# A change to a kernel

A Trainium2 kernel in Tile for eight cores. Each change is traced through the code before it is run; then its result is given, and at the end why.

## The reference

~~~python
import numpy as np
import jax
import jax.numpy as jnp
def _softmax(x, axis=-1):
    return jax.nn.softmax(x, axis=axis)
def _gelu(x):
    return jax.nn.gelu(x, approximate=True)
def _silu(x):
    return jax.nn.silu(x)
def _sigmoid(x):
    return jax.nn.sigmoid(x)
def _layernorm(x, axis=-1, eps=1e-05):
    m = jnp.mean(x, axis=axis, keepdims=True)
    v = jnp.var(x, axis=axis, keepdims=True)
    return (x - m) / jnp.sqrt(v + eps)
def _scatter_add(tgt, idx, src, axis=0):
    return tgt.at[idx].add(src)
def _segment_sum(src, seg, n):
    return jax.ops.segment_sum(src, seg, n)
kernel_name = 'mk_flamingo_gated_d1_seqx_r4_717db2'
def setup_float32(seed: int=0):
    np.random.seed(seed)
    _w = jnp.asarray
    def _rec_inputs():
        import jax
        import jax.numpy as jnp
        _rk = jax.random.key(0)
        x = -0.0002928 + 1 * jax.random.normal(jax.random.fold_in(_rk, 1), (4, 1024, 256), jnp.float32)
        _lenS = 1024 - jax.random.randint(jax.random.fold_in(_rk, 7), (4,), 0, max(1, 1024 // 4) + 1, jnp.int32)
        _lenS2 = 64 - jax.random.randint(jax.random.fold_in(_rk, 8), (4,), 0, max(1, 64 // 4) + 1, jnp.int32)
        _ctx_1024P = jax.random.normal(jax.random.fold_in(_rk, 11), (4, 16, 256), jnp.float32)
        _ctx_1024c = jax.random.dirichlet(jax.random.fold_in(_rk, 511), 0.3 * jnp.ones((16,), jnp.float32), (4, 64))
        _ctx_1024t = jnp.einsum('bsk,bkd->bsd', _ctx_1024c, _ctx_1024P)
        _ctx_1024t = _ctx_1024t * jax.lax.rsqrt(jnp.mean(jnp.square(_ctx_1024t)) + 1e-12) * 0.953939
        ctx_1024 = -1.39393e-06 + 0.999914 * (_ctx_1024t + 0.3 * jax.random.normal(jax.random.fold_in(_rk, 611), (4, 64, 256), jnp.float32))
        _g = jax.random.normal(jax.random.fold_in(_rk, 9001), (2, 1), jnp.float32)
        _g = jnp.sign(_g) * jnp.maximum(jnp.abs(_g), 1.0) + (_g == 0) * 1.0
        g_xattn = _g[0]
        g_ffn = _g[1]
        return (x, ctx_1024, g_xattn, g_ffn)
    x, ctx_1024, g_xattn, g_ffn = _rec_inputs()
    def _L0_xattn_setup():
        import jax, jax.numpy as jnp
        import numpy as np
        B, L, D_MODEL = (2, 512, 256)
        N_HEADS, D_K = (16, 64)
        key = jax.random.key(0)
        ks = jax.random.split(key, 8)
        std = float(np.sqrt(2.0 / (D_MODEL + D_K)))
        std_p = float(np.sqrt(1.0 / (N_HEADS * D_K)))
        return {'q': jax.random.normal(ks[0], (B, L, D_MODEL), jnp.float32), 'k': jax.random.normal(ks[1], (B, L, D_MODEL), jnp.float32), 'v': jax.random.normal(ks[2], (B, L, D_MODEL), jnp.float32), 'w_qs': jax.random.normal(ks[3], (N_HEADS, D_MODEL, D_K), jnp.float32) * std, 'w_ks': jax.random.normal(ks[4], (N_HEADS, D_MODEL, D_K), jnp.float32) * std, 'w_vs': jax.random.normal(ks[5], (N_HEADS, D_MODEL, D_K), jnp.float32) * std, 'w_proj': jax.random.normal(ks[6], (D_MODEL, N_HEADS * D_K), jnp.float32) * std_p, 'b_proj': jnp.zeros((D_MODEL,), jnp.float32)}
    _L0_xattn_all = _L0_xattn_setup()
    _L0_xattn_in = {k: v for k, v in _L0_xattn_all.items() if k in ('w_qs', 'w_ks', 'w_vs', 'w_proj', 'b_proj')}
    del _L0_xattn_all
    def _L0_ffn_setup():
        import jax, jax.numpy as jnp
        import numpy as np
        K = 2
        key = jax.random.key(0)
        k1, k2, k3, k4 = jax.random.split(key, 4)
        B, S, D, E, F = (2, 256, 256, 8, 1024)
        x = jax.random.normal(k1, (B, S, D), dtype=jnp.float32)
        gate_w = jax.random.normal(k2, (E, D), dtype=jnp.float32) * (1.0 / np.sqrt(D))
        w1 = jax.random.normal(k3, (E, D, F), dtype=jnp.float32) * (1.0 / np.sqrt(D))
        w2 = jax.random.normal(k4, (E, F, D), dtype=jnp.float32) * (1.0 / np.sqrt(F))
        return {'x': x, 'gate_w': gate_w, 'w1': w1, 'w2': w2}
    _L0_ffn_all = _L0_ffn_setup()
    _L0_ffn_in = {k: v for k, v in _L0_ffn_all.items() if k in ('gate_w', 'w1', 'w2')}
    del _L0_ffn_all
    return {'x': x, 'ctx_1024': ctx_1024, 'g_xattn': g_xattn, 'g_ffn': g_ffn, 'L0_xattn_w_qs': _L0_xattn_in['w_qs'], 'L0_xattn_w_ks': _L0_xattn_in['w_ks'], 'L0_xattn_w_vs': _L0_xattn_in['w_vs'], 'L0_xattn_w_proj': _L0_xattn_in['w_proj'], 'L0_xattn_b_proj': _L0_xattn_in['b_proj'], 'L0_ffn_gate_w': _L0_ffn_in['gate_w'], 'L0_ffn_w1': _L0_ffn_in['w1'], 'L0_ffn_w2': _L0_ffn_in['w2']}
def reference_float32(x, ctx_1024, g_xattn, g_ffn, L0_xattn_w_qs, L0_xattn_w_ks, L0_xattn_w_vs, L0_xattn_w_proj, L0_xattn_b_proj, L0_ffn_gate_w, L0_ffn_w1, L0_ffn_w2):
    import jax
    import jax.numpy as jnp
    def _L0_xattn_ref(q, k, v, w_qs, w_ks, w_vs, w_proj, b_proj):
        import jax, jax.numpy as jnp
        import numpy as np
        B, L, D_MODEL = (2, 512, 256)
        N_HEADS, D_K = (16, 64)
        qh = jnp.einsum('bld,hdk->hblk', q, w_qs)
        kh = jnp.einsum('bld,hdk->hblk', k, w_ks)
        vh = jnp.einsum('bld,hdk->hblk', v, w_vs)
        attn = jax.nn.softmax(jnp.einsum('hblk,hbmk->hblm', qh, kh), axis=-1)
        out = jnp.einsum('hblm,hbmk->hblk', attn, vh) * qh
        out = out.transpose(1, 2, 0, 3).reshape(q.shape[0], q.shape[1], -1)
        return out @ w_proj.T + b_proj
    def _L0_ffn_ref(x, gate_w, w1, w2):
        import jax, jax.numpy as jnp
        import numpy as np
        K = 2
        D = x.shape[-1]
        xt = x.reshape(-1, D)
        T = xt.shape[0]
        E = gate_w.shape[0]
        logits = jnp.einsum('td,ed->te', xt, gate_w)
        w_topk, sel = jax.lax.top_k(logits, K)
        w_topk = jax.nn.softmax(w_topk.astype(jnp.float32), axis=-1).astype(x.dtype)
        combine = jnp.zeros((T, E), dtype=x.dtype)
        combine = combine.at[jnp.arange(T)[:, None], sel].add(w_topk)
        h = jax.nn.silu(jnp.einsum('td,edf->tef', xt, w1))
        y = jnp.einsum('tef,efd->ted', h, w2)
        out = jnp.einsum('ted,te->td', y, combine)
        return out.reshape(x.shape)
    x = x + jnp.tanh(g_xattn[0]) * _L0_xattn_ref(_layernorm(x, axis=-1), ctx_1024, ctx_1024, L0_xattn_w_qs, L0_xattn_w_ks, L0_xattn_w_vs, L0_xattn_w_proj, L0_xattn_b_proj)
    x = x + jnp.tanh(g_ffn[0]) * _L0_ffn_ref(_layernorm(x, axis=-1), L0_ffn_gate_w, L0_ffn_w1, L0_ffn_w2)
    return x
_drawn_inputs = setup_float32
def setup_float32(seed=0):
    import zlib
    import numpy as np
    out = dict(_drawn_inputs(seed))
    spreads = {'L0_xattn_b_proj': (0.0, 0.1)}
    factors = {}
    for name, (base, spread) in spreads.items():
        noise = np.random.default_rng([zlib.crc32(name.encode()), seed]).standard_normal(out[name].shape)
        drawn = base * np.exp(spread * noise) if base else spread * noise
        out[name] = jnp.asarray(drawn.astype(out[name].dtype))
    for name, factor in factors.items():
        out[name] = (out[name] * factor).astype(out[name].dtype)
    return out
def setup_inputs():
    return {k: jnp.asarray(v).astype(jnp.bfloat16) for k, v in setup_float32(0).items()}
def reference(**inputs):
    out = reference_float32(**{k: v.astype(jnp.float32) for k, v in inputs.items()})
    return jax.tree.map(lambda v: v.astype(jnp.bfloat16), out)
~~~

## The kernel

This version passes the check below. Parts that the changes do not touch are left out, as marked.

~~~python
from concourse import bass, mybir
from concourse.libnrt import ArmIdentity
from concourse.replica_groups import get_dma_mask_from_physical
F32 = mybir.dt.float32
F16 = mybir.dt.float16
BF16 = mybir.dt.bfloat16
ACT = mybir.ActivationFunctionType
ALU = mybir.AluOpType
AX = mybir.AxisListType
PS = bass.MemoryType.PSUM
I32 = mybir.dt.int32
U32 = mybir.dt.uint32
NT = 4
CAP = 96
def input_shard_spec():
    return {
        "x": (("core_a", "core_b"), "hbm", None),
        "ctx_1024": (("core_a", "core_b"), None, None),
    }
def kernel(tc, ins, outs):
    nc = tc.nc
    x, ctx = ins["x"], ins["ctx_1024"]
# ... lines 23 to 26 left out
    with (
        tc.tile_pool(name="const", bufs=1) as cp,
        tc.tile_pool(name="act", bufs=1) as ap,
        tc.tile_pool(name="work", bufs=2) as wp_,
        tc.tile_pool(name="moe", bufs=2) as mo,
        tc.tile_pool(name="psum", bufs=1, space=PS, reuse_waits="tile") as ps,
    ):
        at_scope = tc.tile_pool(name="attn", bufs=1)
        at = at_scope.__enter__()
        def bank(shape, dtype, name, tag):
            return ps.tile(shape, dtype, name=name, tag=tag, bufs={"a": 2, "b": 2, "c": 1, "v": 2, "r": 1}[tag])
        def after(inst, earlier):
            tc.add_manual_dep(inst.ins, earlier.ins.name, mybir.DependencyInfo(mybir.DependencyClass.NoSync, mybir.DependencyReason.DATA),
                              reason="issue order")
        nc.scalar.preload_act_table_set("natural_log_exp_and_others")
        xs = cp.tile([128, NT, 256], BF16, name="xs")
# ... lines 43 to 45 left out
        cs = at.tile([64, 256], BF16, name="cs")
        nc.scalar.dma_start(out=cs[:], in_=ctx[:, :, :].rearrange("b m d -> (b m) d"))
        gx = cp.tile([128, 2], BF16, name="gx")
        nc.gpsimd.dma_start(out=gx[:, 0:1], in_=ins["g_xattn"][:].rearrange("(o d) -> o d", o=1).broadcast_to([128, 1]))
        nc.gpsimd.dma_start(out=gx[:, 1:2], in_=ins["g_ffn"][:].rearrange("(o d) -> o d", o=1).broadcast_to([128, 1]))
        wq_s = at.tile([128, 2, 1024], BF16, name="wq_s")
        wk_s = at.tile([128, 2, 1024], BF16, name="wk_s")
# ... lines 53 to 57 left out
        wv_s = at.tile([128, 2, 16, 64], BF16, name="wv_s")
        for c in range(2):
            nc.sync.dma_start(out=wv_s[:, c], in_=wv[:, c * 128:(c + 1) * 128, :].rearrange("h p k -> p h k"))
        wpT = at.tile([128, 8, 256], BF16, name="wpT")
        nc.sync.dma_start(out=wpT[:], in_=wp[:, :], transpose=True)
        w1_s = cp.tile([128, 8, 2, 1024], BF16, name="w1_s")
        w2_s = cp.tile([128, 8, 8, 256], BF16, name="w2_s")
# ... lines 65 to 67 left out
        warm = cp.tile([128, 512], BF16, name="warm")
        nc.vector.memset(warm[:], 0.0)
        idf = cp.tile([128, 128], F16, name="idf")
# ... lines 71 to 73 left out
        idb = cp.tile([128, 128], BF16, name="idb")
        nc.gpsimd.tensor_copy(idb[:], idf[:])
        epst = cp.tile([128, 1], F32, name="epst")
        nc.vector.memset(epst[:], 1e-5)
        kbd = at.tile([128, 8, 128], F16, name="kbd")
        nc.vector.memset(kbd[:], 0.0)
        vbd = at.tile([128, 8, 128], F16, name="vbd")
        nc.vector.memset(vbd[:], 0.0)
        mx = at.tile([128, NT, 128], BF16, name="mx")
        nc.vector.memset(mx[:], 0.0)
        bp_s = at.tile([128, 256], BF16, name="bp_s")
        nc.gpsimd.dma_start(out=bp_s[:], in_=bp[:].rearrange("(o d) -> o d", o=1).broadcast_to([128, 256]))
        gw_s = cp.tile([8, 256], BF16, name="gw_s")
        nc.gpsimd.dma_start(out=gw_s[:], in_=gw[:, :])
        nind = at.tile([128, 8, 2, 64], BF16, name="nind")
# ... lines 89 to 91 left out
        ones_bd = cp.tile([128, 128], F16, name="ones_bd")
# ... lines 93 to 95 left out
        ones_f = cp.tile([128, 128], F16, name="ones_f")
        nc.gpsimd.memset(ones_f[:], 1.0)
        ust = cp.tile([128, 128], F16, name="ust")
        nc.gpsimd.affine_select(out=ust[:], in_=ones_f[:], compare_op=ALU.is_gt, fill=0.0,
                                base=0, pattern=[[1, 128]], channel_multiplier=-1)
        io_i = cp.tile([128, CAP], I32, name="io_i")
        nc.gpsimd.iota(io_i[:], pattern=[[1, CAP]], base=1, channel_multiplier=0)
        io1 = cp.tile([128, CAP], F16, name="io1")
        nc.gpsimd.tensor_copy(io1[:], io_i[:])
        ip_i = cp.tile([128, 1], I32, name="ip_i")
        nc.gpsimd.iota(ip_i[:], pattern=[[0, 1]], base=1, channel_multiplier=1)
        sid = cp.tile([128, 1], F32, name="sid")
        nc.gpsimd.tensor_copy(sid[:], ip_i[:])
        ie_i = cp.tile([128, 2, 2, 8], I32, name="ie_i")
        nc.gpsimd.iota(ie_i[:], pattern=[[0, 2], [0, 2], [1, 8]], base=0, channel_multiplier=0)
        ioe = cp.tile([128, 2, 2, 8], F32, name="ioe")
        nc.gpsimd.tensor_copy(ioe[:], ie_i[:])
        eo_i = cp.tile([128, 2, 8], I32, name="eo_i")
        nc.gpsimd.iota(eo_i[:], pattern=[[0, 2], [CAP, 8]], base=-1, channel_multiplier=0)
        eoff = cp.tile([128, 2, 8], F32, name="eoff")
        nc.gpsimd.tensor_copy(eoff[:], eo_i[:])
        mhalf = cp.tile([128, 2], F32, name="mhalf")
        nc.gpsimd.memset(mhalf[:], -0.5)
        mone = cp.tile([128, 2], F32, name="mone")
        nc.gpsimd.memset(mone[:], -1.0)
        euler = cp.tile([128, 2], F32, name="euler")
        nc.gpsimd.memset(euler[:], 2.718281828459045)
        xn = at.tile([128, NT, 256], F16, name="xn")
        st1 = ap.tile([128, NT, 6], F32, name="st1")
        mv1 = ap.tile([128, NT, 2], F32, name="mv1")
        rs1 = ap.tile([128, NT], F32, name="rs1")
        def act_rstd(mv, rs, g):
            sl = slice(2 * g, 2 * g + 2)
            lv = wp_.tile([128, 2], F32, name="lv")
            nc.scalar.activation(lv[:], mv[:, sl, 1], ACT.Ln, bias=epst[:])
            nc.scalar.activation(rs[:, sl], lv[:], ACT.Exp, scale=-0.5)
# ... lines 132 to 139 left out
        tga = cp.tile([128, 2], F32, name="tga")
# ... lines 141 to 144 left out
        tg = cp.tile([128, 2], F32, name="tg")
        nc.vector.tensor_scalar(tg[:], tga[:], -2.0, 1.0, op0=ALU.mult, op1=ALU.add)
        bg = at.tile([128, 256], F32, name="bg")
        nc.gpsimd.tensor_scalar(bg[:], bp_s[:], tg[:, 0:1], None, op0=ALU.mult)
        xsb = at.tile([128, NT, 256], F32, name="xsb")
        for t in range(NT):
            nc.gpsimd.tensor_tensor(xsb[:, t, :], xs[:, t, :], bg[:], op=ALU.add)
        xnT = at.tile([128, 2, 512], F16, name="xnT")
        ctT = at.tile([128, 2, 128], BF16, name="ctT")
        gT = cp.tile([128, 2, 8], F16, name="gT")
        qT = at.tile([128, 8, 512], F16, name="qT")
        mxT = at.tile([128, 512], BF16, name="mxT")
        ao = at.tile([128, 8, 512], F16, name="ao")
        x1 = ap.tile([128, NT, 256], F16, name="x1")
        xn2 = ap.tile([128, NT, 256], F16, name="xn2")
        st2 = ap.tile([128, NT, 6], F32, name="st2")
        mv2 = ap.tile([128, NT, 2], F32, name="mv2")
        rs2 = ap.tile([128, NT], F32, name="rs2")
        lg = ap.tile([128, NT, 8], F32, name="lg")
        v8 = ap.tile([128, NT, 8], F32, name="v8")
        ix8 = ap.tile([128, NT, 8], U32, name="ix8")
        mk = ap.tile([128, NT, 2, 8], F32, name="mk")
        mskp = ap.tile([128, 2, 3, 8], F16, name="mskp")
        nc.gpsimd.memset(mskp[:], 0.0)
        cw = ap.tile([128, NT, 8], F32, name="cw")
        sidx = ap.tile([128, 2, 2], I32, name="sidx")
        swt = ap.tile([128, 2, 2], F32, name="swt")
        cnt = ap.tile([128, 2, 8], F32, name="cnt")
        rk = ap.tile([128, NT, 8], F32, name="rk")
        def transpose_xn(g):
            px = bank([128, 2, 256], F16, "px", "rv"[g])
            for c in range(2):
                for t in range(2):
                    nc.tensor.transpose(px[:, c, t * 128:(t + 1) * 128], xn[:, 2 * g + t, c * 128:(c + 1) * 128], idf[:])
            (nc.scalar.copy if g else nc.vector.tensor_copy)(xnT[:, :, g * 256:(g + 1) * 256], px[:])
        def keys(hf):
            pk = bank([128, 4, 64], F32, "pk", "c")
            for j in range(4):
                for c in range(2):
                    nc.tensor.matmul(pk[:, j, :], wk_s[:, c, (hf * 4 + j) * 128:(hf * 4 + j + 1) * 128], ctT[:, c, 0:64],
                                     start=(c == 0), stop=(c == 1))
            copy = nc.scalar.copy if hf else nc.vector.tensor_copy
            copy(kbd[0:64, hf * 4:hf * 4 + 4, 0:64], pk[0:64])
            copy(kbd[64:128, hf * 4:hf * 4 + 4, 64:128], pk[64:128])
        def queries(g, j0, eng=None, tag="v"):
            if True:
                pq = bank([128, 2, 256], F32, "pq", tag)
                for j in range(2):
                    for c in range(2):
                        nc.tensor.matmul(pq[:, j, :], wq_s[:, c, (j0 + j) * 128:(j0 + j + 1) * 128],
                                         xnT[:, c, g * 256:(g + 1) * 256], start=(c == 0), stop=(c == 1))
                (eng.tensor_copy if eng else nc.scalar.copy)(qT[:, j0:j0 + 2, g * 256:(g + 1) * 256], pq[:])
        s1s, pms = {}, {}
        def s1_pe(hf, t, tag="a"):
            s1 = s1s[hf, t] = bank([128, 4, 128], F32, "s1", tag)
            for j in range(4):
                nc.tensor.matmul(s1[:, j, :], qT[:, hf * 4 + j, t * 128:(t + 1) * 128], kbd[:, hf * 4 + j, :],
                                 start=True, stop=True)
        def max_dve(hf, t):
            nc.vector.tensor_reduce(mx[:, t, hf * 8:hf * 8 + 8], s1s[hf, t][:].rearrange("p j (h m) -> p (j h) m", h=2),
                                    axis=AX.X, op=ALU.max)
        def mx_pe(g):
            pm = pms[g] = bank([128, 2, 128], BF16, "pm", "a")
            for t in range(2):
                nc.tensor.transpose(pm[:, t, :], mx[:, 2 * g + t, :], idb[:])
        def mx_dve(g):
            nc.vector.tensor_copy(mxT[:, g * 256:(g + 1) * 256], pms[g][:].rearrange("p t m -> p (t m)"))
        exps, avs, lns, rcs, qss = {}, {}, {}, {}, {}
        def s2_pe(g, j0):
            tk = slice(g * 256, (g + 1) * 256)
            s2 = exps[g, j0] = bank([128, 2, 256], F32, "s2", "b")
            for j in range(2):
                nc.tensor.matmul(s2[:, j, :], kbd[:, j0 + j, :], qT[:, j0 + j, tk], start=(j == 0), stop=False,
                                 skip_group_check=True)
        def s2_max_pe(g, j0):
            for j in range(2):
                nc.tensor.matmul(exps[g, j0][:, j, :], nind[:, j0 + j].rearrange("p a m -> p (a m)"),
                                 mxT[:, g * 256:(g + 1) * 256], start=False, stop=True, skip_group_check=True)
        def exp_act(g, j0):
            pT = wp_.tile([128, 2, 256], F16, name="pT", bufs=5)
            nc.scalar.activation(pT[:], exps[g, j0][:], ACT.Exp)
            exps[g, j0] = pT
        def sm_pe(g, j0, tag="c"):
            pT = exps[g, j0]
            sm = lns[g, j0] = bank([128, 2, 256], F32, "sm", tag)
            nc.tensor.matmul(sm[:].rearrange("p j m -> p (j m)"), ones_bd[:], pT[:].rearrange("p j m -> p (j m)"),
                             start=True, stop=True)
        def av_pe(g, j0):
            pT = exps[g, j0]
            av = avs[g, j0] = bank([128, 2, 256], F32, "av", "a" if (g and j0 % 4) or (g, j0) == (0, 6) else "v")
            for j in range(2):
                nc.tensor.matmul(av[:, j, :], vbd[:, j0 + j, :], pT[:, j, :], start=True, stop=True)
        def ln_act(g, j0):
            ls = wp_.tile([128, 2, 256], F32, name="ls", bufs=3)
            nc.scalar.activation(ls[:], lns[g, j0][:], ACT.Ln)
            lns[g, j0] = ls
        def rc_act(g, j0):
            rc = rcs[g, j0] = wp_.tile([128, 2, 256], F16, name="rc", bufs=4)
            nc.scalar.activation(rc[:], lns[g, j0][:], ACT.Exp, scale=-1.0)
        def qs_mul(g, j0, eng):
            qs = qss[g, j0] = wp_.tile([128, 2, 256], F16, name="qs", bufs=4)
            eng.tensor_tensor(qs[:], rcs[g, j0][:], qT[:, j0:j0 + 2, g * 256:(g + 1) * 256], op=ALU.mult)
        def ao_dve(g, j0, *js):
            tk = slice(g * 256, (g + 1) * 256)
            if not js:
                nc.vector.tensor_tensor(ao[:, j0:j0 + 2, tk], avs[g, j0][:], qss[g, j0][:], op=ALU.mult)
            for j in js:
                nc.vector.tensor_tensor(ao[:, j0 + j, tk], avs[g, j0][:, j, :], qss[g, j0][:, j, :], op=ALU.mult)
        pvs = {}
        def values_pe(n, tag="v"):
            pv = pvs[n] = bank([128, 4, 2, 64], F32, "pv", tag)
            for c in range(2):
                nc.tensor.matmul(pv[:].rearrange("p a b k -> p (a b) k"), ctT[:, c, :],
                                 wv_s[:, c, n * 8:n * 8 + 8, :], start=(c == 0), stop=(c == 1))
        def values_dve(n):
            nc.vector.tensor_copy(vbd[0:64, n * 4:n * 4 + 4, 0:64], pvs[n][0:64, :, 0, :])
            nc.vector.tensor_copy(vbd[64:128, n * 4:n * 4 + 4, 64:128], pvs[n][64:128, :, 1, :])
        def values(n, tag="v"):
            values_pe(n, tag)
            values_dve(n)
        def router_weights():
            gst = cp.tile([8, 6], F32, name="gst")
            gmv = cp.tile([8, 2], F32, name="gmv")
            gc = cp.tile([8, 256], F16, name="gc")
            nc.vector.bn_stats(gst[:], gw_s[:])
            nc.vector.bn_aggr(gmv[:], gst[:])
            nc.vector.tensor_scalar(gc[:], gw_s[:], gmv[:, 0:1], None, op0=ALU.subtract)
            pg = bank([128, 2, 8], F16, "pg", "b")
            for c in range(2):
                nc.tensor.transpose(pg[:, c, :], gc[:, c * 128:(c + 1) * 128], idf[0:8, 0:8])
            nc.vector.tensor_copy(gT[:], pg[:])
        rt = {}
        def pp_pe(g, *js):
            if js[0] == 0:
                rt["pp", g] = bank([128, 2, 256], F32, "pp", "r")
            for j in js:
                for t in range(2):
                    nc.tensor.matmul(rt["pp", g][:, t, :], ao[:, j, (2 * g + t) * 128:(2 * g + t + 1) * 128], wpT[:, j, :],
                                     start=(j == 0 and t == 0), stop=(j == 7), skip_group_check=True)
        def x1_dve(g):
            for t in range(2):
                nc.vector.scalar_tensor_tensor(x1[:, 2 * g + t, :], rt["pp", g][:, t, :], tg[:, 0:1], xsb[:, 2 * g + t, :],
                                               op0=ALU.mult, op1=ALU.add)
        def stats_dve(t):
            nc.vector.bn_stats(st2[:, t, :], x1[:, t, :])
        def rstd_dve(g):
            sl = slice(2 * g, 2 * g + 2)
            for t in (2 * g, 2 * g + 1):
                nc.vector.bn_aggr(mv2[:, t, :], st2[:, t, :])
            if g:
                ve = wp_.tile([128, 2], F32, name="ve")
                nc.gpsimd.tensor_scalar(ve[:], mv2[:, sl, 1], 1e-5, None, op0=ALU.add)
                nc.gpsimd.tensor_tensor(rs2[:, sl], ve[:], mhalf[:], op=ALU.pow)
            else:
                act_rstd(mv2, rs2, g)
        def xn2_dve(g):
            for t in (2 * g, 2 * g + 1):
                nc.vector.tensor_scalar(xn2[:, t, :], x1[:, t, :], mv2[:, t, 0:1], rs2[:, t:t + 1],
                                        op0=ALU.subtract, op1=ALU.mult)
        def px2_pe(g):
            px2 = rt["px2", g] = bank([128, 2, 2, 128], F16, "px2", "r")
            for t in range(2):
                for c in range(2):
                    nc.tensor.transpose(px2[:, t, c, :], x1[:, 2 * g + t, c * 128:(c + 1) * 128], idf[:])
        def xT2_dve(g):
            xT2 = rt["xT2", g] = wp_.tile([128, 2, 2, 128], F16, name="xT2")
            nc.vector.tensor_copy(xT2[:], rt["px2", g][:])
        def pl_pe(g):
            pl = rt["pl", g] = bank([128, 2, 8], F32, "pl", "r")
            for t in range(2):
                for c in range(2):
                    nc.tensor.matmul(pl[:, t, :], rt["xT2", g][:, t, c, :], gT[:, c, :], start=(c == 0), stop=(c == 1))
        def mask_dve(g):
            pl = rt["pl", g]
            msk = mskp[:, g, 1:3, :]
            for t in range(2):
                nc.vector.max(v8[:, 2 * g + t, :], pl[:, t, :])
            for t in range(2):
                nc.vector.tensor_scalar(msk[:, t, :], pl[:, t, :], v8[:, 2 * g + t, 1:2], None, op0=ALU.is_ge)
            nc.vector.tensor_copy(lg[:, 2 * g:2 * g + 2, :], pl[:])
        def pr_pe(g):
            pr = rt["pr", g] = bank([128, 2, 8], F32, "pr", "r")
            nc.tensor.matmul(pr[:], ust[:], mskp[:, g, 1:3, :], start=True, stop=False)
            nc.tensor.matmul(pr[:], ones_f[:], mskp[:, g, 0:2, :], start=False, stop=True)
        def rk_dve(g):
            nc.vector.scalar_tensor_tensor(rk[:, 2 * g:2 * g + 2, :], rt["pr", g][:], 1.0, mskp[:, g, 1:3, :],
                                           op0=ALU.add, op1=ALU.mult)
        def longest_list(g):
            pn = bank([128, 8], F32, "pn", "c")
            for t in range(2):
                nc.tensor.matmul(pn[:], ones_f[:], mskp[:, g, 1 + t, :], start=(t == 0), stop=(t == 1))
            nc.vector.tensor_copy(cnt[:, g], pn[:])
        scr = [nc.dram_tensor(f"rw_scr{g}", [32, 128], F16) for g in range(2)]
        rwB = [None, None]
        def keep_warm(n):
            pz = bank([128, 512], F32, "pz", "b")
            for i in range(n):
                nc.tensor.matmul(pz[:], warm[:, 0:128], warm[:], start=True, stop=True)
        def choices_dve(g):
            sl = slice(2 * g, 2 * g + 2)
            for t in (2 * g, 2 * g + 1):
                nc.vector.max_index(ix8[:, t, :], v8[:, t, :], lg[:, t, :])
            ixf = wp_.tile([128, 2, 2], F32, name="ixf")
            nc.vector.tensor_copy(ixf[:], ix8[:, sl, 0:2])
            nc.vector.tensor_tensor(mk[:, sl], ioe[:], ixf[:].unsqueeze(3).broadcast_to([128, 2, 2, 8]), op=ALU.is_equal)
        tb = {}
        def weights_pool(g):
            sl = slice(2 * g, 2 * g + 2)
            dm = wp_.tile([128, 2], F32, name="dm")
            nc.gpsimd.tensor_tensor(dm[:], v8[:, sl, 1], v8[:, sl, 0], op=ALU.subtract)
            nc.gpsimd.tensor_tensor(dm[:], dm[:], rs2[:, sl], op=ALU.mult)
            ed = wp_.tile([128, 2], F32, name="ed")
            nc.gpsimd.tensor_tensor(ed[:], euler[:], dm[:], op=ALU.pow)
            wt = tb["wt", g] = wp_.tile([128, 2, 2], F32, name="wt")
            nc.gpsimd.tensor_scalar(wt[:, 0], ed[:], 1.0, None, op0=ALU.add)
            nc.gpsimd.tensor_tensor(wt[:, 0], wt[:, 0], mone[:], op=ALU.pow)
            nc.gpsimd.tensor_scalar(wt[:, 0], wt[:, 0], tg[:, 1:2], None, op0=ALU.mult)
            nc.gpsimd.tensor_tensor(wt[:, 1], wt[:, 0], ed[:], op=ALU.mult)
        def table_pool(g):
            sl = slice(2 * g, 2 * g + 2)
            wt = tb["wt", g]
            rw = tb["rw", g] = wp_.tile([128, 2, 2, 8], F16, name="rw")
            nc.gpsimd.tensor_copy(rw[:, 0], rk[:, sl, :])
            wa = wp_.tile([128, 2, 8], F32, name="wa")
            wb = wp_.tile([128, 2, 8], F32, name="wb")
            nc.gpsimd.tensor_tensor(wa[:], mk[:, sl, 0, :], wt[:, 0].unsqueeze(2).broadcast_to([128, 2, 8]), op=ALU.mult)
            nc.gpsimd.tensor_tensor(wb[:], mk[:, sl, 1, :], wt[:, 1].unsqueeze(2).broadcast_to([128, 2, 8]), op=ALU.mult)
            nc.gpsimd.tensor_tensor(cw[:, sl, :], wa[:], wb[:], op=ALU.add)
            nc.gpsimd.tensor_copy(rw[:, 1], cw[:, sl, :])
        def table_pe(g):
            pt = tb["pt", g] = bank([32, 128], F16, "pt", "r")
            nc.tensor.transpose(pt[:], tb["rw", g][:].rearrange("p a t e -> p (a t e)"), idf[:])
        def table_dve(g):
            rwT = wp_.tile([32, 128], F16, name="rwT")
            nc.vector.tensor_copy(rwT[:], tb["pt", g][:])
            nc.sync.dma_start(out=scr[g][:, :], in_=rwT[:])
            rwB[g] = mo.tile([128, 8, 2, 2, 128], F16, name="rwB")
            sv = scr[g][:, :].rearrange("(a t e) p -> e a t p", a=2, e=8)
            for e in range(8):
                for a in range(2):
                    nc.sync.dma_start(out=rwB[g][:, e, a], in_=sv[e, a].unsqueeze(0).broadcast_to([128, 2, 128]))
        y_scr = nc.dram_tensor("y_scr", [8 * CAP, 256], F16)
        def slots_pool():
            mk0, rk0 = mk[:, 0:2], rk[:, 0:2, :]
            sel = wp_.tile([128, 2, 2, 2, 8], F32, name="sel")
            sl = wp_.tile([128, 2, 2, 8], F32, name="sl")
            nc.gpsimd.tensor_scalar(sl[:, 0], rk0, float(CAP), None, op0=ALU.min)
            nc.gpsimd.tensor_tensor(sl[:, 0], sl[:, 0], eoff[:], op=ALU.add)
            nc.gpsimd.tensor_scalar(sl[:, 1], rk0, float(CAP), None, op0=ALU.is_le)
            for a in range(2):
                nc.gpsimd.tensor_tensor(sel[:, a], mk0, sl[:, a].unsqueeze(2).broadcast_to([128, 2, 2, 8]), op=ALU.mult)
            tb["sel"] = sel
        def slots_dve():
            sr = tb["sr"] = wp_.tile([128, 2, 2, 2], F32, name="sr")
            nc.vector.tensor_reduce(sr[:].rearrange("p a t k -> p (a t k)"), tb["sel"][:].rearrange("p a t k e -> p (a t k) e"),
                                    axis=AX.X, op=ALU.add)
        def slots_end_pool():
            nc.gpsimd.tensor_copy(sidx[:], tb["sr"][:, 0])
            nc.gpsimd.tensor_tensor(swt[:], tb["sr"][:, 1], tb["wt", 0][:].rearrange("p k t -> p t k"), op=ALU.mult)
# ... lines 404 to 406 left out
        def P_dve(g, e):
            P = Ps[g, e] = mo.tile([128, 2, CAP], F16, name="P", bufs=6)
            for t in range(2):
                nc.vector.tensor_scalar(P[:, t, :], io1[:], rk[:, 2 * g + t, e:e + 1], None, op0=ALU.is_equal)
        def xg_pe(g, e):
            xgp = xgs[g, e] = bank([128, 2, CAP], F32, "xgp", "a")
            for c in range(2):
                for t in range(2):
                    nc.tensor.matmul(xgp[:, c, :], xn2[:, 2 * g + t, c * 128:(c + 1) * 128], Ps[g, e][:, t, :],
                                     start=(t == 0), stop=(t == 1))
        def xg_dve(g, e):
            xg = mo.tile([128, 2, CAP], F16, name="xg", bufs=3)
            nc.vector.tensor_copy(xg[:], xgs[g, e][:])
            xgs[g, e] = xg
        def dispatch(g, e):
            P_dve(g, e)
            xg_pe(g, e)
            xg_dve(g, e)
        def hidden(g, e, tags="ab"):
            xg = xgs[g, e]
            h = hs[g, e] = mo.tile([128, 8, CAP], F16, name="h", bufs=3)
            for jj in range(2):
                ph = bank([128, 4, CAP], F32, "ph", tags[jj])
                for k in range(4):
                    j = jj * 4 + k
                    for c in range(2):
                        nc.tensor.matmul(ph[:, k, :], w1_s[:, e, c, j * 128:(j + 1) * 128], xg[:, c, :],
                                         start=(c == 0), stop=(c == 1))
                nc.scalar.activation(h[:, jj * 4:jj * 4 + 4, :], ph[:], ACT.Silu)
        def project(g, e):
            pyT = bank([128, 2, CAP], F32, "pyT", "v")
            for c in range(2):
                for j in range(8):
                    nc.tensor.matmul(pyT[:, c, :], w2_s[:, e, j, c * 128:(c + 1) * 128], hs[g, e][:, j, :],
                                     start=(j == 0), stop=(j == 7))
            yT = yTs[g, e] = mo.tile([128, 2, CAP], F16, name="yT", bufs=3)
            nc.scalar.copy(yT[:], pyT[:])
        def rows(g, e):
            py = bank([128, 256], F16, "py", "v")
            for c in range(2):
                nc.tensor.transpose(py[0:CAP, c * 128:(c + 1) * 128], yTs[g, e][:, c, :], idf[:])
            keep_rows(g, e, py)
        def project_rows(g, e):
            py = bank([128, 256], F32, "py", "v")
            for j in range(8):
                rt["py"] = nc.tensor.matmul(py[0:CAP], hs[g, e][:, j, :], w2_s[:, e, j, :], start=(j == 0), stop=(j == 7))
            keep_rows(g, e, py)
        def keep_rows(g, e, py):
            y = ys[g, e] = mo.tile([128, 256], F16, name=f"y{e}")
            nc.vector.tensor_copy(y[0:CAP], py[0:CAP])
            if g == 0:
                nc.sync.dma_start(out=y_scr[e * CAP:(e + 1) * CAP, :], in_=y[0:CAP])
        def weigh(g, e):
            W = mo.tile([128, 256], F16, name=f"W{e}")
            rb = rwB[g][0:CAP, e].rearrange("s a t p -> s a (t p)")
            nc.vector.scalar_tensor_tensor(W[0:CAP], rb[:, 0], sid[0:CAP], rb[:, 1], op0=ALU.is_equal, op1=ALU.mult)
            Ws[g].append(W)
        for i in range(10):
            pz = bank([128, 512], F32, "pz", "a")
            nc.tensor.matmul(pz[:], warm[:, 0:128], warm[:], start=True, stop=True)
        transpose_xn(0)
        pc = bank([128, 2, 64], BF16, "pc", "c")
        for c in range(2):
            nc.tensor.transpose(pc[:, c, :], cs[:, c * 128:(c + 1) * 128], idb[0:64, 0:64])
# ... lines 471 to 475 left out
        with tc.manual_schedule(engines=by_hand):
            pool, dve, act = nc.gpsimd, nc.vector, nc.scalar
            queries(0, 0)
            queries(0, 2)
# ... lines 480 to 504 left out
            max_dve(0, 2)
            sm_pe(0, 0)
            ln_act(0, 0)
            s2_pe(0, 4)
            s2_max_pe(0, 4)
            exp_act(0, 4)
            rc_act(0, 0)
            qs_mul(0, 0, pool)
            s1_pe(0, 3)
            max_dve(0, 3)
            sm_pe(0, 2, "r")
            ln_act(0, 2)
            s2_pe(0, 6)
            s2_max_pe(0, 6)
            exp_act(0, 6)
            rc_act(0, 2)
            qs_mul(0, 2, pool)
            s1_pe(1, 2)
            max_dve(1, 2)
            s1_pe(1, 3)
            max_dve(1, 3)
            sm_pe(0, 4)
            ln_act(0, 4)
            rc_act(0, 4)
            qs_mul(0, 4, pool)
            values(0)
            values_pe(1, "a")
            mx_pe(1)
            mx_dve(1)
            values_dve(1)
            sm_pe(0, 6, "r")
            ln_act(0, 6)
            rc_act(0, 6)
            av_pe(0, 0)
            ao_dve(0, 0)
            s2_pe(1, 0)
            s2_max_pe(1, 0)
            exp_act(1, 0)
            av_pe(0, 2)
            ao_dve(0, 2)
            s2_pe(1, 2)
            s2_max_pe(1, 2)
            exp_act(1, 2)
            qs_mul(0, 6, dve)
            av_pe(0, 4)
            ao_dve(0, 4)
            av_pe(0, 6)
            ao_dve(0, 6)
            sm_pe(1, 0)
            ln_act(1, 0)
            rc_act(1, 0)
            qs_mul(1, 0, pool)
            pp_pe(0, 0, 1)
            pp_pe(0, 2, 3)
            pp_pe(0, 4, 5)
            sm_pe(1, 2, "a")
            ln_act(1, 2)
            rc_act(1, 2)
            qs_mul(1, 2, pool)
            pp_pe(0, 6, 7)
            x1_dve(0)
            s2_pe(1, 4)
            s2_max_pe(1, 4)
            exp_act(1, 4)
            s2_pe(1, 6)
            s2_max_pe(1, 6)
            exp_act(1, 6)
            px2_pe(0)
            stats_dve(0)
            stats_dve(1)
            xT2_dve(0)
            sm_pe(1, 4)
            ln_act(1, 4)
            rstd_dve(0)
            rc_act(1, 4)
            qs_mul(1, 4, pool)
            av_pe(1, 0)
            pl_pe(0)
            keep_warm(1)
            mask_dve(0)
            weights_pool(0)
            sm_pe(1, 6)
            ln_act(1, 6)
            rc_act(1, 6)
            qs_mul(1, 6, pool)
            av_pe(1, 4)
            pr_pe(0)
            keep_warm(3)
            xn2_dve(0)
            rk_dve(0)
            P_dve(0, 0)
            xg_pe(0, 0)
            P_dve(0, 1)
            xg_dve(0, 0)
            xg_pe(0, 1)
            av_pe(1, 2)
            xg_dve(0, 1)
            P_dve(0, 2)
            ao_dve(1, 0)
            hidden(0, 0, "bb")
            ao_dve(1, 2)
            hidden(0, 1)
            pp_pe(1, 0, 1)
            pp_pe(1, 2, 3)
            choices_dve(0)
            slots_pool()
            av_pe(1, 6)
        of = out[:, :, :].rearrange("b l d -> (b l d)").rearrange("(r p t d) -> p t r d", r=8, p=128, t=NT)
        phys = {ArmIdentity(k, n=128).logical: ArmIdentity(k, n=128).pa for k in range(128)}
        ot = ap.tile([128, NT, 256], BF16, name="ot")
        at_scope.__exit__(None, None, None)
        with tc.tile_pool(name="tail", bufs=1, reuse_waits="tile") as tp:
            every = tp.tile([128, NT, 8, 256], BF16, name="every")
            flag = ap.tile([128, 1], I32, name="flag")
            with tc.manual_schedule(engines=by_hand):
                xg_pe(0, 2)
                P_dve(0, 3)
                ao_dve(1, 4)
                xg_dve(0, 2)
                ao_dve(1, 6)
                project(0, 0)
                slots_dve()
                slots_end_pool()
                hidden(0, 2)
                rows(0, 0)
                P_dve(0, 4)
                xg_pe(0, 3)
                longest_list(0)
                xg_dve(0, 3)
                project(0, 1)
                P_dve(0, 5)
                pp_pe(1, *range(4, 8))
                x1_dve(1)
                hidden(0, 3)
                rows(0, 1)
                xg_pe(0, 4)
                xg_dve(0, 4)
                stats_dve(2)
                stats_dve(3)
                rstd_dve(1)
                px2_pe(1)
                project(0, 2)
                xT2_dve(1)
                hidden(0, 4)
                rows(0, 2)
                P_dve(0, 6)
                xg_pe(0, 5)
                xg_dve(0, 5)
                pl_pe(1)
                mask_dve(1)
                project(0, 3)
                xn2_dve(1)
                weights_pool(1)
                hidden(0, 5)
                rows(0, 3)
                xg_pe(0, 6)
                xg_dve(0, 6)
                pr_pe(1)
                rk_dve(1)
                longest_list(1)
                nc.vector.tensor_reduce(flag[:], cnt[:].rearrange("p g e -> p (g e)"), axis=AX.X, op=ALU.max)
                P_dve(0, 7)
                choices_dve(1)
                table_pool(1)
                nc.gpsimd.memset(every[:], 0.0)
                project(0, 4)
                hidden(0, 6)
                rows(0, 4)
                xg_pe(0, 7)
                xg_dve(0, 7)
                project(0, 5)
                P_dve(1, 0)
                hidden(0, 7)
                rows(0, 5)
                P_dve(1, 1)
                xg_pe(1, 0)
                xg_dve(1, 0)
                project(0, 6)
                xg_pe(1, 1)
                xg_dve(1, 1)
                hidden(1, 0)
                rows(0, 6)
                table_pe(1)
                table_dve(1)
                project(0, 7)
            with tc.collective(replica_groups=[list(range(8))], shared_outs=[every[:]], sems=NT) as cc:
                yts = {}
                def fetch(t):
                    for k in range(2):
                        yt = yts[t, k] = tp.tile([128, 256], F16, name=f"yt{t}{k}")
                        nc.gpsimd.indirect_dma_start(out=yt[:], out_offset=None, in_=y_scr[:, :],
                                                     in_offset=bass.IndirectOffsetOnAxis(ap=sidx[:, t, k:k + 1], axis=0))
                def fetched(t):
                    ya = tp.tile([128, 256], F32, name=f"ya{t}")
                    nc.vector.scalar_tensor_tensor(ya[:], yts[t, 0][:], swt[:, t, 0:1], x1[:, t, :], op0=ALU.mult, op1=ALU.add)
                    nc.vector.scalar_tensor_tensor(ot[:, t, :], yts[t, 1][:], swt[:, t, 1:2], ya[:], op0=ALU.mult, op1=ALU.add)
                    nc.sync.dma_start(out=of[:, t, 0, :], in_=ot[:, t, :])
                def combine(t):
                    g = t // 2
                    acc = bank([128, 256], F32, "acc", "cr"[t % 2])
                    for e in range(8):
                        mm = nc.tensor.matmul(acc[:], Ws[g][e][0:CAP, (t % 2) * 128:(t % 2 + 1) * 128], ys[g, e][0:CAP],
                                         start=(e == 0), stop=(e == 7))
                        if e == 0:
                            after(mm, rt["py"])
                    summed = nc.vector.tensor_tensor(ot[:, t, :], acc[:], x1[:, t, :], op=ALU.add)
                    nc.scalar.dma_start(out=of[:, t, 0, :], in_=ot[:, t, :])
                    return summed
                def send(g):
                    for arm in tc.SwitchCoreId([mybir.EngineType.Pool], n=128):
                        rank = arm.logical % 8
                        root = arm.logical - rank
                        if rank == 0 and g == 0:
                            cc.wait_entry_barrier(synchronizes=[every[:]])
                        for t in (2 * g, 2 * g + 1):
                            if rank:
                                cc.remote_dma(every[:, t, rank, :], ot[:, t, :], remote_sem=cc.sems[t], pid=phys[root].pnc,
                                              routing_id=phys[root].rid,
                                              dma_engine_mask=get_dma_mask_from_physical(arm.pa.phys, phys[root].phys))
                            else:
                                n = sum(get_dma_mask_from_physical(phys[root + r].phys, arm.pa.phys).bit_count()
                                        for r in range(1, 8))
                                cc.wait_inc(cc.sems[t], n, acquire=[every[:, t]])
                def store(t):
                    return nc.sync.dma_start(out=of[:, t, 1:, :], in_=every[:, t, 1:, :])
                engines = mybir.ALL_ENGINES
                _, (longest,) = nc.values_load_multi_w_load_instructions(flag[0:1, 0:1], engines, min_val=0, max_val=256)
                with tc.If(longest > CAP):
                    wt0 = tb["wt", 0]
                    wab = tp.tile([128, 2, 2, 8], F32, name="wab")
# ... lines 735 to 738 left out
                    wov = tp.tile([128, NT, 8], F32, name="wov")
                    nc.vector.scalar_tensor_tensor(wov[:], rk[:], float(CAP), cw[:], op0=ALU.is_gt, op1=ALU.mult)
                    xo = tp.tile([128, 2, 512], F16, name="xo")
                    for g in range(2):
                        px = bank([128, 2, 2, 128], F16, "px", "r")
                        for t in range(2):
                            for c in range(2):
                                nc.tensor.transpose(px[:, c, t, :], xn2[:, 2 * g + t, c * 128:(c + 1) * 128], idf[:])
                        nc.vector.tensor_copy(xo[:, :, g * 256:(g + 1) * 256], px[:].rearrange("p c t m -> p c (t m)"))
                    le = tp.tile([128, 8], F32, name="le")
                    nc.vector.tensor_tensor(le[:], cnt[:, 0], cnt[:, 1], op=ALU.max)
                    over = tp.tile([128, 8], F32, name="over")
                    nc.vector.tensor_scalar(over[:], le[:], float(CAP), None, op0=ALU.is_gt)
                    n_f = tp.tile([128, 1], F32, name="n_f")
                    nc.vector.tensor_reduce(n_f[:], over[:], axis=AX.X, op=ALU.add)
                    lu = tp.tile([128, 8], F32, name="lu")
                    nc.vector.scalar_tensor_tensor(lu[:], le[:], 8.0, ioe[:, 0, 0, :], op0=ALU.mult, op1=ALU.add)
                    lv8 = tp.tile([128, 8], F32, name="lv8")
                    nc.vector.max(lv8[:], lu[:])
                    lix = tp.tile([128, 8], U32, name="lix")
                    nc.vector.max_index(lix[:], lv8[:], lu[:])
                    oi = tp.tile([128, 9], I32, name="oi")
                    nc.vector.tensor_copy(oi[:, 0:8], lix[:])
                    nc.vector.tensor_copy(oi[:, 8:9], n_f[:])
                    _, (n_over,) = nc.values_load_multi_w_load_instructions(oi[0:1, 8:9], engines, min_val=0, max_val=8)
                    with tc.For_i(0, n_over) as i:
                        _, (e,) = nc.values_load_multi_w_load_instructions(oi[0:1, bass.ds(i, 1)], engines, min_val=0, max_val=7)
                        w1e, w2e = w1_s[:, bass.ds(e, 1)], w2_s[:, bass.ds(e, 1)]
                        ho = tp.tile([128, 8, 512], F16, name="ho")
                        for j in range(8):
                            ph = bank([128, 512], F32, "pho", "cr"[j % 2])
                            for c in range(2):
                                nc.tensor.matmul(ph[:], w1e[:, 0, c, j * 128:(j + 1) * 128], xo[:, c, :],
                                                 start=(c == 0), stop=(c == 1))
                            nc.scalar.activation(ho[:, j, :], ph[:], ACT.Silu)
                        for t in range(NT):
                            py = bank([128, 256], F32, "pyo", "cr"[t % 2])
                            for j in range(8):
                                nc.tensor.matmul(py[:], ho[:, j, t * 128:(t + 1) * 128], w2e[:, 0, j, :],
                                                 start=(j == 0), stop=(j == 7))
                            nc.vector.scalar_tensor_tensor(x1[:, t, :], py[:], wov[:, t, bass.ds(e, 1)], x1[:, t, :],
                                                           op0=ALU.mult, op1=ALU.add)
                with tc.manual_schedule(engines=by_hand - {mybir.EngineType.Pool}):
                    P_dve(1, 2)
                    for e in range(1, 8):
                        hidden(1, e)
                        rows(1, e - 2) if e > 1 else rows(0, 7)
                        if e < 7:
                            xg_pe(1, e + 1)
                            xg_dve(1, e + 1)
                        if e == 1:
                            P_dve(1, 3)
                            P_dve(1, 4)
                        if e == 2:
                            P_dve(1, 6)
                            P_dve(1, 7)
                        if e == 1:
                            fetch(0)
                            fetch(1)
                        if e == 3:
                            weigh(1, 0)
                        if e in (4, 5):
                            fetched(e - 4)
                        if e == 6:
                            weigh(1, 3)
                            weigh(1, 4)
                        if e == 7:
                            weigh(1, 6)
                        project(1, e - 1)
                        if e == 1:
                            P_dve(1, 5)
                        if e == 4:
                            weigh(1, 1)
                        if e == 5:
                            weigh(1, 2)
                            send(0)
                        if e == 6:
                            weigh(1, 5)
                        if e == 7:
                            weigh(1, 7)
                    project_rows(1, 7)
                    rows(1, 6)
                store(0)
                store(1)
                combine(2)
                last = combine(3)
                send(1)
                tc.add_manual_dep(store(2).ins, last.ins.name, mybir.DependencyInfo(mybir.DependencyClass.Sync, mybir.DependencyReason.DATA),
                                  reason="sends before stores")
                store(3)
~~~

## The check

Each version is built for the chip and then run in the instruction-level simulator with its race detector on. The run must end, and the outputs must be finite and agree with the reference within bounds. A version can fail by a data race, a semaphore race, a deadlock, NaN or inf, wrong values, a read of memory that it has not written, or a refusal by the build. The simulator fills memory that was never written with NaN and refuses most reads of bytes that still belong to an earlier tile. Tile gives a tile its slot at its first write; tiles of one tag take their slots in the order in which the code first writes them, while other ready work may be reordered; a deadlock over slots is found when the kernel is built. The race detector takes semaphore waits and drains, with what follows from them, as order. Queue order serves between TensorE's matmuls and transposes, except in the row-tile case below; on another engine it does not order a compute instruction's write after an earlier compute instruction's read, whatever the distance. It also counts as data races, when nothing orders them, two engines on one PSUM bank and 32-partition quadrant, reads included; two matmuls from different row tiles of one tiling mode into one bank and quadrant; and two Pool instructions in which different Q7 cores both read or both write the same 16 partitions, the cores being counted from each operand's start partition. A wait on an engine's compute instruction covers its earlier compute instructions. Most reads of SBUF or PSUM bytes last written under another tensor's name are refused, padding included.

## Change 1, to the kernel above

~~~diff
--- before.py
+++ after.py
@@ -276,7 +276,7 @@
         rt = {}
         def pp_pe(g, *js):
             if js[0] == 0:
-                rt["pp", g] = bank([128, 2, 256], F32, "pp", "r")
+                rt["pp", g] = bank([128, 2, 256], F32, "pp", "rc"[g])
             for j in js:
                 for t in range(2):
                     nc.tensor.matmul(rt["pp", g][:, t, :], ao[:, j, (2 * g + t) * 128:(2 * g + t + 1) * 128], wpT[:, j, :],
@@ -330,7 +330,7 @@
             nc.vector.scalar_tensor_tensor(rk[:, 2 * g:2 * g + 2, :], rt["pr", g][:], 1.0, mskp[:, g, 1:3, :],
                                            op0=ALU.add, op1=ALU.mult)
         def longest_list(g):
-            pn = bank([128, 8], F32, "pn", "c")
+            pn = bank([128, 8], F32, "pn", "r")
             for t in range(2):
                 nc.tensor.matmul(pn[:], ones_f[:], mskp[:, g, 1 + t, :], start=(t == 0), stop=(t == 1))
             nc.vector.tensor_copy(cnt[:, g], pn[:])
@@ -553,10 +553,12 @@
             sm_pe(1, 0)
             ln_act(1, 0)
             rc_act(1, 0)
-            qs_mul(1, 0, pool)
+            qs_mul(1, 0, dve)
             pp_pe(0, 0, 1)
             pp_pe(0, 2, 3)
             pp_pe(0, 4, 5)
+            av_pe(1, 0)
+            ao_dve(1, 0)
             sm_pe(1, 2, "a")
             ln_act(1, 2)
             rc_act(1, 2)
@@ -578,18 +580,17 @@
             rstd_dve(0)
             rc_act(1, 4)
             qs_mul(1, 4, pool)
-            av_pe(1, 0)
             pl_pe(0)
-            keep_warm(1)
             mask_dve(0)
             weights_pool(0)
-            sm_pe(1, 6)
+            sm_pe(1, 6, "b")
             ln_act(1, 6)
             rc_act(1, 6)
             qs_mul(1, 6, pool)
             av_pe(1, 4)
             pr_pe(0)
-            keep_warm(3)
+            pp_pe(1, 0, 1)
+            keep_warm(1)
             xn2_dve(0)
             rk_dve(0)
             P_dve(0, 0)
@@ -600,11 +601,9 @@
             av_pe(1, 2)
             xg_dve(0, 1)
             P_dve(0, 2)
-            ao_dve(1, 0)
             hidden(0, 0, "bb")
             ao_dve(1, 2)
             hidden(0, 1)
-            pp_pe(1, 0, 1)
             pp_pe(1, 2, 3)
             choices_dve(0)
             slots_pool()
@@ -810,9 +809,9 @@
                         if e == 4:
                             weigh(1, 1)
                         if e == 5:
-                            weigh(1, 2)
                             send(0)
                         if e == 6:
+                            weigh(1, 2)
                             weigh(1, 5)
                         if e == 7:
                             weigh(1, 7)
~~~

### Trace

1. The diff, in order.
 - `pp_pe`: pp(0) stays in tag "r"; pp(1) goes to tag "c" (one bank each).
 - `longest_list`: pn goes from "c" to "r".
 - `qs_mul(1, 0, ...)` goes from pool to dve; `av_pe(1, 0)` and `ao_dve(1, 0)` move up, after `pp_pe(0, 4, 5)`.
 - The old `av_pe(1, 0)` and one `keep_warm(1)` go; sm(1,6) goes from "c" to "b"; `keep_warm(3)` becomes `keep_warm(1)`; `pp_pe(1, 0, 1)` moves up, after `pr_pe(0)`.
 - The old `ao_dve(1, 0)` and `pp_pe(1, 0, 1)` go.
 - `weigh(1, 2)` moves from the e == 5 branch to the e == 6 branch, before `weigh(1, 5)`.

2. Tag "c" (one slot): does pp(1) block anything while it is held? It is first written after sm(1,4), whose reader `ln_act(1, 4)` stands earlier in the code. It lives until `x1_dve(1)`. Printed "c" users in that span: sm(1,6) has left for "b" and pn(0) for "r". The next one, `combine(2)`, takes "cr"[0] after `x1_dve(1)`; the pho/pyo tiles of the If block also come later. PE never waits on itself through this slot.

3. Tag "r" (one slot): pp(0), px2(0), pl(0), pr(0), pn(0), px2(1), pl(1), pr(1), pn(1), pt(1). Each has its reader before the next first write: `rk_dve(0)` precedes pn(0), and the copy to `cnt[:, 0]` precedes px2(1). A [128, 8] F32 tile fits the bank. No cycle.

4. Tag "b" (two slots): s2(1,4), s2(1,6), sm(1,6), pz, then the two ph of `hidden(0, 0, "bb")`. sm(1,6) needs `exp_act(1, 4)`, which is already earlier on ACT. pz needs `exp_act(1, 6)`. The first ph can need `ln_act(1, 6)`, which depends on the earlier `sm_pe(1, 6, "b")`. The dropped warm matmuls had no reader, so no data or wait is lost.

5. Can the early group-1 head stall? On DVE, `qs_mul(1, 0, dve)` needs rc(1,0), which comes from sm(1,0), issued before on PE. Its operands are SBUF tiles from partition 0, the same form as `qs_mul(0, 6, dve)`. qs has bufs=4, so qs(1,0) takes qs(0,0)'s slot, freed by `ao_dve(0, 0)`. `av_pe(1, 0)` has j0 % 4 == 0, hence tag "v", whose earlier av tiles have their `ao_dve` readers before it. `ao_dve(1, 0)` has one PSUM input and one SBUF input. PE does not need a later DVE result before av(1,0), so this closes.

6. Does `pp_pe(1, 0, 1)` read written ao? It reads j = 0 and 1, tokens 256 to 511. `ao_dve(1, 0)` writes exactly `ao[:, 0:2, 256:512]`, now earlier. `start` is true only for j = 0, t = 0; t = 1 finds clear bits and overwrites, as the Trainium skill describes on its PSUM page. The bank stays pp(1)'s alone until j = 7, so the sums survive the interleaved matmuls.

7. Does moving `weigh(1, 2)` matter beyond timing? `weigh` ends in `Ws[g].append(W)`: position in the list depends on call order, not on e. Run of the loop after the change:
 - e = 3: weigh 0. e = 4: weigh 1, after project. e = 5: no weigh.
 - e = 6: weigh 3 and weigh 4 before `project(1, 5)`; after it, weigh 2, then weigh 5.
 - e = 7: weigh 6, then weigh 7.
 
 The list is W0, W1, W3, W4, W2, W5, W6, W7. Before, it was 0 through 7 in order.

8. The consumer: `Ws[g][e][0:CAP, ...]` against `ys[g, e][0:CAP]`, with ys keyed by expert. At e = 2 the product is W3 with y2; at e = 3, W4 with y3; at e = 4, W2 with y4. Each W scatters slot rows by its own expert's ranks and weights. Tokens of group 1 (t = 2, 3) routed to experts 2, 3 or 4 therefore receive another expert's row, usually of another token. Ws is created in lines left out, but `append` and the integer index fix its order.

9. Is the result finite, and is it large enough to see? All W and y rows 0:CAP are written and finite, so no NaN arises and no unwritten byte is read. With top 2 of 8, many of the 256 group-1 tokens choose one of these three experts. The gate is tanh of a magnitude of at least 1, so the FFN term is a substantial part of the output.

10. Weighing: tags, slots and moved reads of the attention part all close. The permuted list is certain on every schedule and sets no wait or slot amiss. The forecast is finite but wrong outputs for the second half of the tokens on every core.

Verdict before the run: it gives wrong values (chance of passing: 3 in 100).

### Result

The version gave wrong values.

~~~text
AssertionError: relative error 1.497169e-01 > 2e-2
assert 0.14971687613719425 < 0.02
~~~

## Trying a fix

Steps 7 and 8 found it: the relative error 1.497169e-01 against 2e-2 is the finite mispairing of W and y rows. The repair restores the append order 0 to 7; calling `weigh(1, 2)` before `weigh(1, 3)` at e == 6 does so and keeps it behind `send(0)`.

~~~diff
--- before.py
+++ after.py
@@ -800,4 +800,5 @@
                             fetched(e - 4)
                         if e == 6:
+                            weigh(1, 2)
                             weigh(1, 3)
                             weigh(1, 4)
@@ -812,5 +813,4 @@
                             send(0)
                         if e == 6:
-                            weigh(1, 2)
                             weigh(1, 5)
                         if e == 7:
~~~

The calls now run 0 and 1, then 2, 3, 4 before `project(1, 5)`, then 5, 6, 7, so each `Ws[1][e]` meets `ys[1, e]` again. W2 has its own tag and one tile for group 1, and its inputs are written long before, so no slot or wait changes. The remaining risk is a fault in the moved attention lines that the wrong values hid; the detector's silence and the steps on tags and slots make it small. Chance of passing: 93 in 100.

The patched version passed the check.

The pass confirms that restoring the append order cures the fault. It tests the patched version as a whole, not each moved line alone, and that version was not run on a chip. No wait is added. The patch gives up only the place of `weigh(1, 2)` after `project(1, 5)`; it stays behind `send(0)`. Storing each W under its expert would also mend it, though the creation of `Ws` is left out.

## Why change 1 failed

`weigh` ends in `Ws[g].append(W)`, so a weight tile's position is set by call order, while `combine` pairs `Ws[g][e]` with `ys[g, e]`, keyed by expert. Before the change the calls ran in expert order, and nothing else protected that pairing.

A chip would be harmed too (not run): the wrong pairing is fixed in the emitted instructions, whatever the timing.

The trace in hindsight. The forecast was right, by the real cause. Step 7 decided it, by listing the append order; step 8 carried it to the wrong products. Both hold when recounted.

One remark in step 2 is false, without effect on its conclusion: `combine(2)` is not the next user of tag "c" after pp(1), since the `pho` and `pyo` tiles of the If block stand before it in the code; all of them come after `x1_dve(1)`. The spans counted in steps 2 to 4 begin after the left-out head of the attention schedule, so that omission does not weaken them. Step 10's "second half of the tokens" holds only if the tokens are counted by tile: `of` has t inside p, so tiles 2 and 3 are two of every four consecutive output rows. Step 8 notes that the creation of `Ws` is left out, which `append` and the integer index make harmless.

The first result settles that the build completed and that the comparison failed. The patched version keeps all the moved attention lines and the new tags, among them pp(1) in "c", pn in "r" and sm(1,6) in "b", and its pass supports steps 2 to 6 together, none of them alone.

To carry over. When a reordering moves a call that appends to a list, write out the append order and compare it with the order that each reader of the list expects, above all where an index also selects from a container keyed in another way.
